# A change to a kernel

A Trainium2 kernel in raw Bass. Each change is traced through the code before it is run; then its result is given, and at the end why.

## The reference

~~~python
import numpy as np
import jax
import jax.numpy as jnp
def _softmax(x, axis=-1):
    return jax.nn.softmax(x, axis=axis)
def _gelu(x):
    return jax.nn.gelu(x, approximate=True)
def _silu(x):
    return jax.nn.silu(x)
def _sigmoid(x):
    return jax.nn.sigmoid(x)
def _layernorm(x, axis=-1, eps=1e-05):
    m = jnp.mean(x, axis=axis, keepdims=True)
    v = jnp.var(x, axis=axis, keepdims=True)
    return (x - m) / jnp.sqrt(v + eps)
def _scatter_add(tgt, idx, src, axis=0):
    return tgt.at[idx].add(src)
def _segment_sum(src, seg, n):
    return jax.ops.segment_sum(src, seg, n)
kernel_name = 'mk_cond_resid_d1_seqx_r2_f87d8e'
def setup_inputs(seed: int=0):
    np.random.seed(seed)
    _w = jnp.asarray
    def _rec_inputs():
        import jax
        import jax.numpy as jnp
        _rk = jax.random.key(seed)
        x = -7.109e-05 + 0.9999 * jax.random.normal(jax.random.fold_in(_rk, 1), (128, 128, 1024), jnp.float32)
        _lenS = 128 - jax.random.randint(jax.random.fold_in(_rk, 7), (128,), 0, max(1, 128 // 4) + 1, jnp.int32)
        _lenS2 = 128 - jax.random.randint(jax.random.fold_in(_rk, 8), (128,), 0, max(1, 128 // 4) + 1, jnp.int32)
        itok_B_0_7 = jax.random.randint(jax.random.fold_in(_rk, 11), (128,), 0, 8, jnp.int32)
        return (x, itok_B_0_7)
    x, itok_B_0_7 = _rec_inputs()
    def _L0_cond_setup():
        import jax, jax.numpy as jnp
        import numpy as np
        B, C, D, T, N_SUBJECTS = (128, 128, 128, 1024, 8)
        key = jax.random.key(seed)
        kx, ks, kw = jax.random.split(key, 3)
        x = jax.random.normal(kx, (B, C, T), dtype=jnp.float32)
        subjects = jax.random.randint(ks, (B,), 0, N_SUBJECTS, dtype=jnp.int64)
        weights = jax.random.normal(kw, (N_SUBJECTS, C, D), dtype=jnp.float32) * (1.0 / C ** 0.5)
        return {'x': x, 'subjects': subjects, 'weights': weights}
    _L0_cond_all = _L0_cond_setup()
    _L0_cond_in = {k: v for k, v in _L0_cond_all.items() if k in ('weights',)}
    del _L0_cond_all
    return {'x': x, 'itok_B_0_7': itok_B_0_7, 'L0_cond_weights': _L0_cond_in['weights']}
def reference(x, itok_B_0_7, L0_cond_weights):
    import jax
    import jax.numpy as jnp
    def _L0_cond_ref(x, subjects, weights):
        import jax, jax.numpy as jnp
        import numpy as np
        B, C, D, T, N_SUBJECTS = (128, 128, 128, 1024, 8)
        w = weights[subjects]
        out = jnp.einsum('bct,bcd->bdt', x, w)
        return out
    x = x + _L0_cond_ref(x, itok_B_0_7, L0_cond_weights)
    return x
_drawn_inputs = setup_inputs
def setup_inputs(seed=0):
    import zlib
    import numpy as np
    out = dict(_drawn_inputs(seed))
    spreads = {}
    factors = {}
    for name, (base, spread) in spreads.items():
        noise = np.random.default_rng([zlib.crc32(name.encode()), seed]).standard_normal(out[name].shape)
        drawn = base * np.exp(spread * noise) if base else spread * noise
        out[name] = jnp.asarray(drawn.astype(out[name].dtype))
    for name, factor in factors.items():
        out[name] = (out[name] * factor).astype(out[name].dtype)
    return out
~~~

## The kernel

This version passes the check below.

~~~python
import numpy as np
import concourse.bass as bass
from concourse import mybir
from contextlib import ExitStack
PSUM_BANK_COLS = 512
DMA_INC = 16
SLOTS = 12
PICK_AHEAD = 4
PRODUCTS = 2
def subject_residual_kernel(nc, x, subjects, weights, out):
    f32, i32 = mybir.dt.float32, mybir.dt.int32
    B, C, T = x.shape
    S, _, D = weights.shape
    assert C == D == nc.NUM_PARTITIONS
    H, R = C // 2, 2
    TILES = B // 2
    LAPS, REST = divmod(TILES, SLOTS)
    assert LAPS and SLOTS % PRODUCTS == 0 and REST % PRODUCTS == 0 and REST == PICK_AHEAD
    BANKS = T // PSUM_BANK_COLS
    LOW, HIGH = slice(0, H), slice(H, C)
    add = mybir.AluOpType.add
    x_of_tile = x.rearrange("(n a) (h r) t -> n (a h) (r t)", a=2, r=R)
    out_of_tile = out.rearrange("(n a) (h r) t -> n (a h) (r t)", a=2, r=R)
    with ExitStack() as ctx:
        x_ring = ctx.enter_context(nc.sbuf_tensor("x_ring", [C, SLOTS, R, T], f32))
        weight_halves = ctx.enter_context(nc.sbuf_tensor("weight_halves", [C, S // 2, R, D], f32))
        weight_bank = ctx.enter_context(nc.sbuf_tensor("weight_bank", [C, S, R, D], f32))
        weight_ring = ctx.enter_context(nc.sbuf_tensor("weight_ring", [C, SLOTS, R, D], f32))
        crossed = ctx.enter_context(nc.sbuf_tensor("crossed", [C, 2, T], f32))
        subject_row = ctx.enter_context(nc.sbuf_tensor("subject_row", [1, B], i32))
        product = [[ctx.enter_context(nc.psum_tensor(f"product{i}_{a}", [D, T], f32)) for a in range(2)]
                   for i in range(PRODUCTS)]
        subjects_in = ctx.enter_context(nc.semaphore("subjects_in"))
        weights_in = ctx.enter_context(nc.semaphore("weights_in"))
        bank_low = ctx.enter_context(nc.semaphore("bank_low"))
        bank_high = ctx.enter_context(nc.semaphore("bank_high"))
        x_in = [ctx.enter_context(nc.semaphore(f"x_in{s}")) for s in range(SLOTS)]
        x_out = [ctx.enter_context(nc.semaphore(f"x_out{s}")) for s in range(SLOTS)]
        picked = ctx.enter_context(nc.semaphore("picked"))
        multiplied = ctx.enter_context(nc.semaphore("multiplied"))
        summed = ctx.enter_context(nc.semaphore("summed"))
        copied = ctx.enter_context(nc.semaphore("copied"))
        joined = ctx.enter_context(nc.semaphore("joined"))
        block = ctx.enter_context(nc.Block())
        @block.sync
        def _(sp):
            def load(tile, slot, stored):
                sp.wait_ge(x_out[slot], stored)
                sp.dma_start(x_ring[:, slot, :, :], x_of_tile[bass.ds(tile, 1)]).then_inc(x_in[slot], DMA_INC)
            sp.dma_start(weight_halves[:, :, :, :],
                         weights.rearrange("(i a) (h r) d -> (a h) i (r d)", a=2, r=R)).then_inc(weights_in, DMA_INC)
            for slot in range(SLOTS):
                sp.dma_start(x_ring[:, slot, :, :], x_of_tile[slot]).then_inc(x_in[slot], DMA_INC)
            with sp.Fori(1, LAPS) as lap:
                for slot in range(SLOTS):
                    load(lap * SLOTS + slot, slot, lap * DMA_INC)
            for slot in range(REST):
                load(LAPS * SLOTS + slot, slot, DMA_INC * LAPS)
        @block.vector
        def _(dve):
            def sums(tile, slot):
                low, high = product[slot % PRODUCTS]
                dve.wait_ge(multiplied, tile + 1)
                dve.tensor_tensor(x_ring[LOW, slot, 0, :], low[LOW, :], x_ring[LOW, slot, 0, :], add)
                dve.tensor_tensor(x_ring[HIGH, slot, 0, :], high[HIGH, :], x_ring[HIGH, slot, 0, :], add)
                dve.tensor_tensor(x_ring[LOW, slot, 1, :], low[HIGH, :], x_ring[LOW, slot, 1, :], add).then_inc(summed, 1)
            dve.sem_inc(summed, PRODUCTS)
            dve.wait_ge(weights_in, DMA_INC)
            for i in range(S // 2):
                for place, parity in ((0, 0), (1, 1)):
                    cols = slice(place * H, (place + 1) * H)
                    dve.tensor_copy(weight_bank[LOW, 2 * i, :, cols], weight_halves[LOW, i, :, parity::2])
                    last = dve.tensor_copy(weight_bank[LOW, 2 * i + 1, :, cols], weight_halves[HIGH, i, :, parity::2])
            last.then_inc(bank_low, 1)
            with dve.Fori(0, LAPS) as lap:
                for slot in range(SLOTS):
                    sums(lap * SLOTS + slot, slot)
            for slot in range(REST):
                sums(LAPS * SLOTS + slot, slot)
        @block.scalar
        def _(act):
            def cross(tile, slot):
                act.wait_ge(multiplied, tile + 1)
                act.copy(crossed[HIGH, slot % 2, :], product[slot % PRODUCTS][1][LOW, :]).then_inc(copied, 1)
            def store(tile, slot):
                act.wait_ge(summed, tile + (PRODUCTS + 1))
                act.wait_ge(joined, tile + 1)
                act.dma_start(out_of_tile[bass.ds(tile, 1)], x_ring[:, slot, :, :]).then_inc(x_out[slot], DMA_INC)
            def step(tile, slot):
                act.wait_ge(joined, tile - 1)
                cross(tile, slot)
                store(tile - 1, (slot - 1) % SLOTS)
            act.dma_start(subject_row[0:1, :], subjects.rearrange("(one b) -> one b", one=1)).then_inc(subjects_in, DMA_INC)
            act.sem_inc(copied, PRODUCTS)
            act.wait_ge(weights_in, DMA_INC)
            for i in range(S // 2):
                for place, parity in ((0, 1), (1, 0)):
                    cols = slice(place * H, (place + 1) * H)
                    act.copy(weight_bank[HIGH, 2 * i, :, cols], weight_halves[LOW, i, :, parity::2])
                    last = act.copy(weight_bank[HIGH, 2 * i + 1, :, cols], weight_halves[HIGH, i, :, parity::2])
            last.then_inc(bank_high, 1)
            cross(0, 0)
            cross(1, 1)
            store(0, 0)
            for slot in range(2, SLOTS):
                act.wait_ge(joined, slot - 1)
                cross(slot, slot)
                store(slot - 1, slot - 1)
            with act.Fori(1, LAPS) as lap:
                for slot in range(SLOTS):
                    step(lap * SLOTS + slot, slot)
            for slot in range(REST):
                step(LAPS * SLOTS + slot, slot)
            store(TILES - 1, REST - 1)
            for slot in range(SLOTS):
                act.wait_ge(x_out[slot], DMA_INC * (LAPS + (slot < REST)))
        @block.gpsimd
        def _(pool):
            def pick(tile, slot):
                for a, half in enumerate((LOW, HIGH)):
                    subject = pool.value_load(subject_row[0:1, bass.ds(tile * 2 + a, 1)], min_val=0, max_val=S - 1)
                    done = pool.tensor_copy(weight_ring[half, slot, :, :], weight_bank[half, bass.ds(subject, 1), :, :])
                done.then_inc(picked, 1)
            def join(tile, slot):
                pool.wait_ge(copied, tile + (PRODUCTS + 1))
                pool.tensor_tensor(x_ring[HIGH, slot, 1, :], crossed[HIGH, slot % 2, :], x_ring[HIGH, slot, 1, :],
                                   add).then_inc(joined, 1)
            pool.wait_ge(subjects_in, DMA_INC)
            pool.wait_ge(bank_low, 1)
            pool.wait_ge(bank_high, 1)
            for tile in range(PICK_AHEAD):
                pick(tile, tile)
            with pool.Fori(0, LAPS) as lap:
                for slot in range(SLOTS):
                    join(lap * SLOTS + slot, slot)
                    pick(lap * SLOTS + (slot + PICK_AHEAD), (slot + PICK_AHEAD) % SLOTS)
            for slot in range(REST):
                join(LAPS * SLOTS + slot, slot)
        @block.tensor
        def _(pe):
            def multiply(tile, slot, landed):
                pe.wait_ge(picked, tile + 1)
                pe.wait_ge(summed, tile + 1)
                pe.wait_ge(copied, tile + 1)
                pe.wait_ge(x_in[slot], landed)
                for n in range(BANKS):
                    cols = slice(n * PSUM_BANK_COLS, (n + 1) * PSUM_BANK_COLS)
                    for r in range(R):
                        for a, half in enumerate((LOW, HIGH)):
                            last = pe.matmul(product[slot % PRODUCTS][a][:, cols], weight_ring[half, slot, r, :],
                                             x_ring[half, slot, r, cols], start=r == 0, stop=r == R - 1,
                                             tile_position=(a * H, 0))
                last.then_inc(multiplied, 1)
            with pe.Fori(0, LAPS) as lap:
                for slot in range(SLOTS):
                    multiply(lap * SLOTS + slot, slot, lap * DMA_INC + DMA_INC)
            for slot in range(REST):
                multiply(LAPS * SLOTS + slot, slot, DMA_INC * (LAPS + 1))
def kernel(x, itok_B_0_7, L0_cond_weights):
    import concourse.bacc as bacc
    from concourse.bass_utils import run_bass_kernel_spmd
    nc = bacc.Bacc("TRN2", target_bir_lowering=False, num_devices=1)
    arrays = {"x": np.ascontiguousarray(x), "subjects": np.ascontiguousarray(itok_B_0_7),
              "weights": np.ascontiguousarray(L0_cond_weights)}
    given = [nc.dram_tensor(name, a.shape, mybir.dt.from_np(a.dtype), kind="ExternalInput").ap()
             for name, a in arrays.items()]
    out = nc.dram_tensor("out", arrays["x"].shape, mybir.dt.float32, kind="ExternalOutput").ap()
    subject_residual_kernel(nc, *given, out)
    return run_bass_kernel_spmd(nc, [arrays], core_ids=[0]).results[0]["out"]
~~~

## The check

Each version is built for the chip and then run in the instruction-level simulator with its race detector on. The run must end, and the outputs must be finite and agree with the reference within bounds. A version can fail by a data race, a semaphore race, a deadlock, NaN or inf, wrong values, a read of memory that it has not written, or a refusal by the build. The simulator fills memory that was never written with NaN and refuses most reads of bytes that still belong to an earlier tile. The race detector takes semaphore waits and drains, with what follows from them, as order. Queue order serves between TensorE's matmuls and transposes, except in the row-tile case below; on another engine it does not order a compute instruction's write after an earlier compute instruction's read, whatever the distance. It also counts as data races, when nothing orders them, two engines on one PSUM bank and 32-partition quadrant, reads included; two matmuls from different row tiles of one tiling mode into one bank and quadrant; and two Pool instructions in which different Q7 cores both read or both write the same 16 partitions, the cores being counted from each operand's start partition. A wait on an engine's compute instruction covers its earlier compute instructions. Most reads of SBUF or PSUM bytes last written under another tensor's name are refused, padding included.

## Change 1, to the kernel above

~~~diff
--- before.py
+++ after.py
@@ -15,9 +15,11 @@
     H, R = C // 2, 2
     TILES = B // 2
     LAPS, REST = divmod(TILES, SLOTS)
-    assert LAPS and SLOTS % PRODUCTS == 0 and REST % PRODUCTS == 0 and REST == PICK_AHEAD
+    assert LAPS and SLOTS % PRODUCTS == 0 and REST % PRODUCTS == 0 and REST == PICK_AHEAD > PRODUCTS
     BANKS = T // PSUM_BANK_COLS
     LOW, HIGH = slice(0, H), slice(H, C)
+    EVEN, ODD = slice(0, H), slice(H, D)
+    EVENS, ODDS = slice(0, S, 2), slice(1, S, 2)
     add = mybir.AluOpType.add
     x_of_tile = x.rearrange("(n a) (h r) t -> n (a h) (r t)", a=2, r=R)
     out_of_tile = out.rearrange("(n a) (h r) t -> n (a h) (r t)", a=2, r=R)
@@ -26,13 +28,15 @@
         weight_halves = ctx.enter_context(nc.sbuf_tensor("weight_halves", [C, S // 2, R, D], f32))
         weight_bank = ctx.enter_context(nc.sbuf_tensor("weight_bank", [C, S, R, D], f32))
         weight_ring = ctx.enter_context(nc.sbuf_tensor("weight_ring", [C, SLOTS, R, D], f32))
-        crossed = ctx.enter_context(nc.sbuf_tensor("crossed", [C, 2, T], f32))
+        eye = ctx.enter_context(nc.sbuf_tensor("eye", [C, H], f32))
         subject_row = ctx.enter_context(nc.sbuf_tensor("subject_row", [1, B], i32))
         product = [[ctx.enter_context(nc.psum_tensor(f"product{i}_{a}", [D, T], f32)) for a in range(2)]
                    for i in range(PRODUCTS)]
         subjects_in = ctx.enter_context(nc.semaphore("subjects_in"))
         weights_in = ctx.enter_context(nc.semaphore("weights_in"))
-        bank_low = ctx.enter_context(nc.semaphore("bank_low"))
+        eye_zero = ctx.enter_context(nc.semaphore("eye_zero"))
+        eye_low = ctx.enter_context(nc.semaphore("eye_low"))
+        eye_high = ctx.enter_context(nc.semaphore("eye_high"))
         bank_high = ctx.enter_context(nc.semaphore("bank_high"))
         x_in = [ctx.enter_context(nc.semaphore(f"x_in{s}")) for s in range(SLOTS)]
         x_out = [ctx.enter_context(nc.semaphore(f"x_out{s}")) for s in range(SLOTS)]
@@ -40,7 +44,6 @@
         multiplied = ctx.enter_context(nc.semaphore("multiplied"))
         summed = ctx.enter_context(nc.semaphore("summed"))
         copied = ctx.enter_context(nc.semaphore("copied"))
-        joined = ctx.enter_context(nc.semaphore("joined"))
         block = ctx.enter_context(nc.Block())
         @block.sync
         def _(sp):
@@ -56,90 +59,81 @@
                     load(lap * SLOTS + slot, slot, lap * DMA_INC)
             for slot in range(REST):
                 load(LAPS * SLOTS + slot, slot, DMA_INC * LAPS)
+        @block.gpsimd
+        def _(pool):
+            pool.memset(eye[:, :], 0.0).then_inc(eye_zero, 1)
+            pool.wait_ge(eye_zero, 1)
+            for begin, made in ((0, eye_low), (H, eye_high)):
+                half = slice(begin, begin + H)
+                pool.affine_select(eye[half, :], eye[half, :], pattern=[[-1, H]], base=0, channel_multiplier=1,
+                                   compare_op=mybir.AluOpType.not_equal, fill=1.0).then_inc(made, 1)
         @block.vector
         def _(dve):
+            def bank(half, source, subjects_of):
+                return dve.tensor_copy(
+                    weight_bank[half, subjects_of, :, :].rearrange("h i r (q k) -> h i r q k", q=2),
+                    weight_halves[source, :, :, :].rearrange("h i r (k q) -> h i r q k", q=2))
+            def add_eye(half, row, columns):
+                cells = weight_bank[half, :, row, columns]
+                return dve.tensor_tensor(cells, cells, eye[half, :].rearrange("h (s k) -> h s k", s=1).broadcast_to(
+                    (H, S, H)), add)
+            def pick(tile, slot):
+                for a, half in enumerate((LOW, HIGH)):
+                    subject = dve.value_load(subject_row[0:1, bass.ds(tile * 2 + a, 1)], min_val=0, max_val=S - 1)
+                    done = dve.tensor_copy(weight_ring[half, slot, :, :], weight_bank[half, bass.ds(subject, 1), :, :])
+                return done
             def sums(tile, slot):
                 low, high = product[slot % PRODUCTS]
                 dve.wait_ge(multiplied, tile + 1)
                 dve.tensor_tensor(x_ring[LOW, slot, 0, :], low[LOW, :], x_ring[LOW, slot, 0, :], add)
-                dve.tensor_tensor(x_ring[HIGH, slot, 0, :], high[HIGH, :], x_ring[HIGH, slot, 0, :], add)
-                dve.tensor_tensor(x_ring[LOW, slot, 1, :], low[HIGH, :], x_ring[LOW, slot, 1, :], add).then_inc(summed, 1)
+                dve.tensor_tensor(x_ring[HIGH, slot, 1, :], high[HIGH, :], x_ring[HIGH, slot, 1, :], add).then_inc(summed, 1)
             dve.sem_inc(summed, PRODUCTS)
             dve.wait_ge(weights_in, DMA_INC)
-            for i in range(S // 2):
-                for place, parity in ((0, 0), (1, 1)):
-                    cols = slice(place * H, (place + 1) * H)
-                    dve.tensor_copy(weight_bank[LOW, 2 * i, :, cols], weight_halves[LOW, i, :, parity::2])
-                    last = dve.tensor_copy(weight_bank[LOW, 2 * i + 1, :, cols], weight_halves[HIGH, i, :, parity::2])
-            last.then_inc(bank_low, 1)
+            bank(LOW, LOW, EVENS)
+            bank(LOW, HIGH, ODDS)
+            dve.wait_ge(eye_low, 1)
+            add_eye(LOW, 1, ODD)
+            dve.wait_ge(eye_high, 1)
+            dve.wait_ge(bank_high, 1)
+            add_eye(HIGH, 0, EVEN)
+            dve.wait_ge(subjects_in, DMA_INC)
+            for tile in range(PICK_AHEAD):
+                pick(tile, tile).then_inc(picked, 1)
             with dve.Fori(0, LAPS) as lap:
                 for slot in range(SLOTS):
                     sums(lap * SLOTS + slot, slot)
+                    pick(lap * SLOTS + (slot + PICK_AHEAD), (slot + PICK_AHEAD) % SLOTS)
             for slot in range(REST):
                 sums(LAPS * SLOTS + slot, slot)
         @block.scalar
         def _(act):
-            def cross(tile, slot):
+            def bank(half, source, subjects_of):
+                return act.copy(
+                    weight_bank[half, subjects_of, :, :].rearrange("h i r (q k) -> h i r q k", q=2),
+                    weight_halves[source, :, :, :].rearrange("h i r (k q) -> h i r q k", q=2))
+            def step(tile, slot):
+                low, high = product[slot % PRODUCTS]
                 act.wait_ge(multiplied, tile + 1)
-                act.copy(crossed[HIGH, slot % 2, :], product[slot % PRODUCTS][1][LOW, :]).then_inc(copied, 1)
-            def store(tile, slot):
+                act.copy(x_ring[LOW, slot, 1, :], low[HIGH, :])
+                act.copy(x_ring[HIGH, slot, 0, :], high[LOW, :]).then_inc(copied, 1)
+                act.wait_ge(copied, tile + (PRODUCTS + 1))
                 act.wait_ge(summed, tile + (PRODUCTS + 1))
-                act.wait_ge(joined, tile + 1)
                 act.dma_start(out_of_tile[bass.ds(tile, 1)], x_ring[:, slot, :, :]).then_inc(x_out[slot], DMA_INC)
-            def step(tile, slot):
-                act.wait_ge(joined, tile - 1)
-                cross(tile, slot)
-                store(tile - 1, (slot - 1) % SLOTS)
             act.dma_start(subject_row[0:1, :], subjects.rearrange("(one b) -> one b", one=1)).then_inc(subjects_in, DMA_INC)
             act.sem_inc(copied, PRODUCTS)
             act.wait_ge(weights_in, DMA_INC)
-            for i in range(S // 2):
-                for place, parity in ((0, 1), (1, 0)):
-                    cols = slice(place * H, (place + 1) * H)
-                    act.copy(weight_bank[HIGH, 2 * i, :, cols], weight_halves[LOW, i, :, parity::2])
-                    last = act.copy(weight_bank[HIGH, 2 * i + 1, :, cols], weight_halves[HIGH, i, :, parity::2])
-            last.then_inc(bank_high, 1)
-            cross(0, 0)
-            cross(1, 1)
-            store(0, 0)
-            for slot in range(2, SLOTS):
-                act.wait_ge(joined, slot - 1)
-                cross(slot, slot)
-                store(slot - 1, slot - 1)
-            with act.Fori(1, LAPS) as lap:
+            bank(HIGH, LOW, EVENS)
+            bank(HIGH, HIGH, ODDS).then_inc(bank_high, 1)
+            with act.Fori(0, LAPS) as lap:
                 for slot in range(SLOTS):
                     step(lap * SLOTS + slot, slot)
             for slot in range(REST):
                 step(LAPS * SLOTS + slot, slot)
-            store(TILES - 1, REST - 1)
             for slot in range(SLOTS):
                 act.wait_ge(x_out[slot], DMA_INC * (LAPS + (slot < REST)))
-        @block.gpsimd
-        def _(pool):
-            def pick(tile, slot):
-                for a, half in enumerate((LOW, HIGH)):
-                    subject = pool.value_load(subject_row[0:1, bass.ds(tile * 2 + a, 1)], min_val=0, max_val=S - 1)
-                    done = pool.tensor_copy(weight_ring[half, slot, :, :], weight_bank[half, bass.ds(subject, 1), :, :])
-                done.then_inc(picked, 1)
-            def join(tile, slot):
-                pool.wait_ge(copied, tile + (PRODUCTS + 1))
-                pool.tensor_tensor(x_ring[HIGH, slot, 1, :], crossed[HIGH, slot % 2, :], x_ring[HIGH, slot, 1, :],
-                                   add).then_inc(joined, 1)
-            pool.wait_ge(subjects_in, DMA_INC)
-            pool.wait_ge(bank_low, 1)
-            pool.wait_ge(bank_high, 1)
-            for tile in range(PICK_AHEAD):
-                pick(tile, tile)
-            with pool.Fori(0, LAPS) as lap:
-                for slot in range(SLOTS):
-                    join(lap * SLOTS + slot, slot)
-                    pick(lap * SLOTS + (slot + PICK_AHEAD), (slot + PICK_AHEAD) % SLOTS)
-            for slot in range(REST):
-                join(LAPS * SLOTS + slot, slot)
         @block.tensor
         def _(pe):
             def multiply(tile, slot, landed):
-                pe.wait_ge(picked, tile + 1)
                 pe.wait_ge(summed, tile + 1)
                 pe.wait_ge(copied, tile + 1)
                 pe.wait_ge(x_in[slot], landed)
@@ -151,6 +145,7 @@
                                              x_ring[half, slot, r, cols], start=r == 0, stop=r == R - 1,
                                              tile_position=(a * H, 0))
                 last.then_inc(multiplied, 1)
+            pe.wait_ge(picked, PICK_AHEAD)
             with pe.Fori(0, LAPS) as lap:
                 for slot in range(SLOTS):
                     multiply(lap * SLOTS + slot, slot, lap * DMA_INC + DMA_INC)
~~~

### Trace

1. Hunks in order.
- The assert gains `> PRODUCTS`; the slices `EVEN`, `ODD`, `EVENS`, `ODDS` are new.
- `crossed` is replaced by `eye` [128, 64] f32. `bank_low` and `joined` go; `eye_zero`, `eye_low`, `eye_high` come.
- A new GpSimd block does a memset of `eye` and two `affine_select`.
- VectorE gains `bank`, `add_eye` and `pick`; `sums` drops to two adds; only the four prologue picks raise `picked`.
- ScalarE: `bank` as two copies; `step` copies two PSUM halves into `x_ring` and stores the same tile.
- The old GpSimd block (`pick`, `join`) is removed.
- TensorE: the per-tile wait on `picked` becomes one `pe.wait_ge(picked, PICK_AHEAD)`.

2. Constants. TILES = 64, LAPS = 5, REST = 4. The assert needs 4 == 4 > 2, which holds. SBUF shrinks: 8 KiB of `crossed` per partition goes, 256 bytes of `eye` come. PSUM is unchanged at four tensors of two banks.

3. Values. `bank` reads column d = 2k+q and writes it at q·64+k, so both halves now hold even outputs at 0..63 and odd outputs at 64..127. For the LOW sample, `low[LOW]` is d = 2k and is added to `x_ring[LOW, slot, 0]` (channel 2h). `low[HIGH]` is d = 2k+1 and is copied to row 1; its residual comes from `add_eye(LOW, 1, ODD)`, which adds 1 where input channel 2h+1 meets output 2k+1. For the HIGH sample, `high[HIGH]` is added to row 1, and `high[LOW]` is copied to row 0 with `add_eye(HIGH, 0, EVEN)`. The arithmetic agrees, provided `eye[HIGH]` is an identity counted from partition 64; the Trainium skill does not say how `affine_select` counts channels, so nothing rests on it.

4. GpSimd. The memset raises `eye_zero`, and `pool.wait_ge(eye_zero, 1)` precedes both selects. The first select reads and writes partitions 0..63, the second 64..127. Counted from each start partition, both use cores 0..3, but on different partitions, so no 16-partition group is shared between them. The memset wrote partitions 64..127 from cores 4..7 and the second select writes them from cores 0..3; the `eye_zero` wait stands between the two.

5. Who writes `weight_bank[LOW]` before `add_eye(LOW, 1, ODD)` reads it? The VectorE stream is:
- `bank(LOW, LOW, EVENS)` writes partitions 0..63, subjects 0, 2, 4, 6, both rows, all 128 columns, with no increment;
- `bank(LOW, HIGH, ODDS)` writes subjects 1, 3, 5, 7, with no increment;
- `dve.wait_ge(eye_low, 1)`;
- `add_eye(LOW, 1, ODD)` reads and writes `weight_bank[LOW, :, 1, 64:128]` for all eight subjects.

`eye_low` is raised by a GpSimd instruction whose only predecessor wait is `eye_zero`, so it carries no order from the VectorE copies. In the passing version the last copy raised `bank_low` and the reader waited on it; both lines are removed. The tail of `bank(LOW, HIGH, ODDS)` is subject 7, row 1, q = 1, which is columns 64..127, inside `cells`. The Trainium skill, VectorE: DVE Perf Modes, states that without a semaphore a Vector instruction reading what the one before it wrote can see stale data, and that the pipeline flush is no fence. No semaphore wait and no drain lies between this write and this read. The add also overwrites bytes that both copies wrote. This pair is unordered on every schedule.

6. `add_eye(HIGH, 0, EVEN)`. Its cells come from ScalarE; `bank(HIGH, HIGH, ODDS).then_inc(bank_high, 1)` covers the earlier copy too, and `dve.wait_ge(bank_high, 1)` and `dve.wait_ge(eye_high, 1)` precede the add. Both SBUF inputs start at partition 64. Ordered and legal.

7. First picks. `pick(0, 0)` reads `weight_bank[LOW, subject]` and then `weight_bank[HIGH, subject]`, including row 0, columns 0..63, just written by `add_eye(HIGH, 0, EVEN)`. The returned instruction of `add_eye` gets no increment, and the only wait between is `subjects_in`, raised by a DMA issued at the start of ScalarE's stream. This is a second read after write on VectorE with no semaphore order.

8. TensorE and the picks. The stream is sums(t), pick(t+4). `summed` starts at 2 and is t+3 after sums(t). multiply(t) waits `summed >= t+1`, that is sums(t−2), while pick(t) is issued after sums(t−4). Tile 4: needs 5, sums(2), after pick(4). Tile 30: needs 31, sums(28), after pick(30), which follows sums(26). Tile 63: needs 64, sums(61), after pick(63), which follows sums(59). A wait on a Vector compute instruction covers its earlier compute instructions. Tiles 0..3 are covered by `picked >= 4`. pick(t+4) overwrites the slot of tile t−8, whose matmuls are behind `dve.wait_ge(multiplied, tile + 1)`. The removed per-tile wait is therefore replaced.

9. PSUM sharing. For one tile VectorE reads `low[LOW]` and `high[HIGH]`; ScalarE reads `low[HIGH]` and `high[LOW]`. On `low` VectorE takes quadrants 0–1 and ScalarE 2–3; on `high` the reverse. No bank and quadrant is shared. Reuse by tile t+2 waits `summed >= t+3` and `copied >= t+3`, both raised by the last reader of tile t.

10. `x_ring`. ScalarE overwrites `[LOW, slot, 1]` and `[HIGH, slot, 0]` after `act.wait_ge(multiplied, tile + 1)`, so the matmul reads and the load are done. VectorE touches the other two quarters. The store of tile 0 waits `copied >= 3` and `summed >= 3`; tile 63 waits for 66 = 2 + 64, reachable on both. Reloads wait on `x_out[slot]`: tile 12 needs 16, tile 60 needs 80, and the final waits are 96 for slots 0..3 and 80 for the others. No cycle: multiply(0) needs 1 on counters preset to 2, and the picks need only the prologue.

11. Legality. The `bank` patterns have four free dimensions (i, r, q, k); on the input, r steps 128 and i steps 256, so the two can merge. The Trainium skill, SBUF — State Buffer, speaks of a 4-D tensor layout for an operand. Whether the builder accepts this form on ScalarE, a zero-step broadcast of `eye`, and `value_load` on VectorE is not shown, so a refusal stays possible but unproven.

12. Weighing. The steady-state loop is ordered by its counts. The prologue holds two unordered same-engine pairs, both certain on every schedule. The first met is the `bank` copies into `weight_bank[LOW]` against `add_eye(LOW, 1, ODD)`, then `add_eye` against the first picks. A build refusal would come earlier but has no printed line behind it, and a wrong `eye` would show only at the end. The run is expected to stop with a data race on `weight_bank` in VectorE's prologue.

Verdict before the run: it fails with a data race (chance of passing: 9 in 100).

### Result

The version failed with a data race.

~~~text
RaceCondition: Single-core race (core 0)
READ(weight_bank) without proper synchronization with prior op WRITE(weight_bank) which is DVE instruction #1, but this READ is only synchronized with DVE instructions through #0.
Prior Instruction I-192 : DVE TensorCopy wait:S[weights_in]>=16 out=[dt.float32@weight_bank_set:[[2048, 64], [512, 4], [1, 256]]] in=[dt.float32@weight_halves_set:[[1024, 64], [128, 8], [1, 2], [2, 64]]] 
Current Instruction I-195 : DVE TensorTensor wait:S[eye_low]>=1 out=[dt.float32@weight_bank_set+192:[[2048, 64], [256, 8], [1, 64]]] in=[dt.float32@weight_bank_set+192:[[2048, 64], [256, 8], [1, 64]], dt.float32@eye_set:[[64, 64], [0, 8], [1, 64]]] op=AluOpType.add 
~~~

## Trying a fix

Step 5 found this: I-192 is `bank(LOW, LOW, EVENS)`, DVE instruction #1, and I-195 is `add_eye(LOW, 1, ODD)`, whose +192 is row 1, column 64, waiting only on `eye_low`. Step 7 names the same slip before the picks; both handoffs need a counted wait.

~~~diff
--- before.py
+++ after.py
@@ -38,4 +38,5 @@
         eye_low = ctx.enter_context(nc.semaphore("eye_low"))
         eye_high = ctx.enter_context(nc.semaphore("eye_high"))
+        bank_low = ctx.enter_context(nc.semaphore("bank_low"))
         bank_high = ctx.enter_context(nc.semaphore("bank_high"))
         x_in = [ctx.enter_context(nc.semaphore(f"x_in{s}")) for s in range(SLOTS)]
@@ -91,10 +92,12 @@
             dve.wait_ge(weights_in, DMA_INC)
             bank(LOW, LOW, EVENS)
-            bank(LOW, HIGH, ODDS)
+            bank(LOW, HIGH, ODDS).then_inc(bank_low, 1)
+            dve.wait_ge(bank_low, 1)
             dve.wait_ge(eye_low, 1)
             add_eye(LOW, 1, ODD)
             dve.wait_ge(eye_high, 1)
             dve.wait_ge(bank_high, 1)
-            add_eye(HIGH, 0, EVEN)
+            add_eye(HIGH, 0, EVEN).then_inc(bank_low, 1)
+            dve.wait_ge(bank_low, 2)
             dve.wait_ge(subjects_in, DMA_INC)
             for tile in range(PICK_AHEAD):
~~~

The wait for 1 covers both VectorE bank copies, and the wait for 2 covers both `add_eye` calls before any pick. The second increment follows the first wait, so the count does not race, and neither wait can deadlock. The steady loop keeps its counts. The remaining risk is a fault hidden until now: `affine_select` numbering channels from partition 64 differently, which would give wrong values, or the picks' loads on VectorE. Chance of passing: 85 in 100.

The patched version passed the check.

The run confirms that the two counted waits satisfy the check, and the `affine_select` doubt closes for the simulator only; the patched version was not run on a chip. The patch cures the fault and keeps the change, except that `bank_low`, which the change removed, comes back, now raised and awaited by VectorE itself. The wait for 2 was not tested alone, so its need is not proven by a run.

## Why change 1 failed

The deciding rule is the check's: it takes semaphore waits and drains, with what follows from them, as order, and queue order on VectorE does not order a read after an earlier write. Whether a chip would return stale values here was not measured. In a model of the engine, a Vector instruction with an SBUF input that starts in another 32-partition quadrant than the first SBUF input of the Vector instruction before it starts only when every earlier one has finished. `add_eye(LOW, 1, ODD)` after `bank(LOW, HIGH, ODDS)` is such an instruction, so a chip may not show the fault, but the check does not take this as order. Before the change, `bank_low` ordered VectorE's copies before GpSimd's reads.

The trace in hindsight. The forecast before the first run was right. Step 5 decided it; it stressed the adjacent second copy, while the message reports the first. Its sentence "No semaphore wait and no drain lies between this write and this read" is false as worded: `dve.wait_ge(eye_low, 1)` lies there, but orders nothing from VectorE's copies. The doubts of step 11 are settled: the build accepted the `bank` patterns, the zero-step broadcast and `value_load` on VectorE. The patched version keeps GpSimd's lines, so the doubt in step 3 about `eye[HIGH]` closes for the simulator only. The second fault, in step 7, was never shown by a run, because the patch mended both handoffs at once.

To carry over. When a change puts a reader of a buffer on the engine that wrote it and drops the old semaphore, check that a drain lies between the two, or that some wait before the read is raised by the writing instruction, by a later compute instruction of that engine, or by another engine that has itself waited on one of these, directly or through other engines. Between TensorE's matmuls and transposes queue order serves, except between two matmuls from different row tiles of one tiling mode into one bank and quadrant. A nearby wait raised by another engine that has not waited, directly or through other engines, on the write or on a later compute instruction of the writing engine, such as `eye_low`, orders nothing between the two.
